# A change to a kernel

A Trainium2 kernel in raw Bass. Each change is traced through the code before it is run; then its result is given, and at the end why.

## The inputs

From the reference program:

~~~python
kernel_name = 'mk_gnn_resnorm_d4_gnn_r64_6b2bac'
~~~

The reference program's inputs, by name, type and shape:

~~~text
x: float32 [128, 768]
src: int32 [2048]
dst: int32 [2048]
edge_attr_32: float32 [2048, 32]
edge_type_3: int32 [2048]
node_type_6: int32 [128]
L0_gnn_W1: float32 [768, 6144]
L0_gnn_a_src1: float32 [8, 768]
L0_gnn_a_dst1: float32 [8, 768]
L0_gnn_b1: float32 [6144]
L0_gnn_W2: float32 [6144, 768]
L0_gnn_a_src2: float32 [1, 768]
L0_gnn_a_dst2: float32 [1, 768]
L0_gnn_b2: float32 [768]
L1_gnn_W_type: float32 [6, 768, 768]
L1_gnn_b_type: float32 [6, 768]
L1_gnn_msg_W1: float32 [1536, 768]
L1_gnn_msg_b1: float32 [768]
L1_gnn_msg_W2: float32 [768, 768]
L1_gnn_msg_b2: float32 [768]
L1_gnn_edge_W1: float32 [32, 192]
L1_gnn_edge_b1: float32 [192]
L1_gnn_edge_W2: float32 [192, 1]
L1_gnn_edge_b2: float32 [1]
L1_gnn_agg_W1: float32 [768, 768]
L1_gnn_agg_b1: float32 [768]
L1_gnn_agg_W2: float32 [768, 768]
L1_gnn_agg_b2: float32 [768]
L1_gnn_out_W: float32 [768, 768]
L1_gnn_out_b: float32 [768]
L1_gnn_ln_g: float32 [768]
L1_gnn_ln_b: float32 [768]
L2_gnn_W1: float32 [768, 2048]
L2_gnn_a1_src: float32 [4, 512]
L2_gnn_a1_dst: float32 [4, 512]
L2_gnn_b1: float32 [2048]
L2_gnn_W2: float32 [2048, 768]
L2_gnn_a2_src: float32 [1, 768]
L2_gnn_a2_dst: float32 [1, 768]
L2_gnn_b2: float32 [768]
L3_gnn_W1: float32 [3, 768, 768]
L3_gnn_q1: float32 [768, 4]
L3_gnn_k1: float32 [768, 4]
L3_gnn_b1: float32 [768]
L3_gnn_W2: float32 [3, 768, 768]
L3_gnn_q2: float32 [768, 1]
L3_gnn_k2: float32 [768, 1]
L3_gnn_b2: float32 [768]
~~~

## The kernel

This version passes the check below. Parts that the changes do not touch are left out, as marked.

~~~python
from contextlib import ExitStack
import concourse.bass as bass
from concourse import mybir
F32 = mybir.dt.float32
F32R = mybir.dt.float32r
BF16 = mybir.dt.bfloat16
F16 = mybir.dt.float16
I32 = mybir.dt.int32
U32 = mybir.dt.uint32
ALU = mybir.AluOpType
ACT = mybir.ActivationFunctionType
P = 128
D = 768
KT = D // P
HALF = D // 2
E = 2048
ET = E // P
EA = 32
H4 = D // 4
TYPES = 6
REL = 3
H0 = 8
H2 = 4
C2 = 512
H3 = 4
C3 = D // H3
SLOPE = 0.2
EPS = 1e-5
TINY = 1e-16
BIG = 1e30
RAW = 8
PIECED = 2
PARTS = 4
FIRST = 2
LAG = 2
CHUNK = 3 * D
NB = H0 * KT + H2 * (C2 // P) + 2 * KT
def build(nc, io, out):
    ctx = ExitStack()
    with ctx:
        def sb(name, shape, dt=F32):
            return ctx.enter_context(nc.sbuf_tensor(name, shape, dt))
        def ps(name):
            return ctx.enter_context(nc.psum_tensor(name, [P, 2, 512], F32))
        def sem(name):
            return ctx.enter_context(nc.semaphore(name))
        chunks = []
        def tiles(w):
            return w.rearrange("(k p) n -> p k n", p=P)
        def add(view):
            chunks.append(view)
            return len(chunks) - 1
# ... lines 53 to 81 left out
        L3W = {}
# ... lines 83 to 87 left out
        N = len(chunks)
        SPLIT = [(L0W1[FIRST, 0], h) for h in range(2)]
# ... lines 90 to 95 left out
        X = sb("X", [P, D])
# ... lines 97 to 99 left out
        G = sb("G", [P, 6, D])
        Hs = sb("Hs", [P, 2, D])
        tmp = sb("tmp", [P, 3, D])
        elT = sb("elT", [P, 3, D])
        bias = sb("bias", [P, 6, D])
        ident = sb("ident", [P, P])
        ones = sb("ones", [P, P])
        iota = sb("iota", [P, REL * P], I32)
        iota16 = sb("iota16", [P, REL * P], F16)
        iotap = sb("iotap", [P, 1], I32)
        cnt3 = sb("cnt3", [P, REL, P])
        far3 = sb("far3", [P, REL, P])
        cnt = sb("cnt", [P, P])
        far = sb("far", [P, P])
        att = sb("att", [P, 3, P])
        tyb = sb("tyb", [P, P], I32)
        biasT = sb("biasT", [P, NB])
        idx = sb("idx", [P, 3, ET], I32)
        idf = sb("idf", [P, 2, ET])
        tyo = sb("tyo", [TYPES, P])
        sewr = sb("sewr", [1, P])
        ew = sb("ew", [P, ET])
        ewhl = sb("ewhl", [P, ET, 2], F32R)
        sew = sb("sew", [P, 1])
        eb2 = sb("eb2", [P, 1])
        alph = sb("alph", [P, 2, 4])
        red = sb("red", [P, 2])
        low3 = sb("low3", [P, 2])
        inv3 = sb("inv3", [P, H3 + 1])
        qk = sb("qk", [P, KT, 8])
        qkn = sb("qkn", [P, 10, REL])
        st = sb("st", [P, 2, 6])
        mv = sb("mv", [P, 4])
        neghalf = sb("neghalf", [P, 1])
        pq = parts[:, 0:4 * D].rearrange("p (a b) -> p a b", a=4)
        el = parts[:, 4 * D:8 * D].rearrange("p (a b) -> p a b", a=4)
        oh = parts[:, 8 * D:8 * D + 2 * ET * P].rearrange("p (t j n) -> p t j n", t=ET, j=2)
        ohe = parts[:, 8 * D + 2 * ET * P:8 * D + 3 * ET * P].rearrange("p (t n) -> p t n", t=ET)
        whi = parts[:, 0:2 * CHUNK].rearrange("p (s k c) -> p s k c", s=PARTS, k=3)
        wlo = parts[:, 2 * CHUNK:4 * CHUNK].rearrange("p (s k c) -> p s k c", s=PARTS, k=3)
        xhi = parts[:, 4 * CHUNK:4 * CHUNK + D]
        xlo = parts[:, 4 * CHUNK + D:4 * CHUNK + 2 * D]
        ohk = bias[:, 0:4, :].rearrange("p a b -> p (a b)").bitcast(BF16).rearrange("p (t n) -> p t n", t=ET)
        ohd = bias[:, 4:6, :].rearrange("p a b -> p (a b)")[:, 0:ET * P // 2].bitcast(BF16).rearrange("p (t n) -> p t n", t=ET)
        eW1 = bias[:, 5, D - 2 * H4:D - H4]
        eW2 = bias[:, 5, D - H4:D]
        ejunk = bias[:, 5, 0:H4]
        ea = lay[:, 0, 0:ET * EA].rearrange("p (t c) -> p t c", t=ET)
        hid = G[:, 0:4, :].rearrange("p a b -> p (a b)").rearrange("p (t c) -> p t c", t=ET)
        bst = Hs[0:NB, 1, 0:P]
        bty = Hs[0:TYPES, 1, :]
        b2row = elT[0:1, 0, :]
        rows = G[:, :, :].rearrange("p a b -> p (a b)").bitcast(I32)
# ... lines 153 to 157 left out
        HP, AC, TP, SB = (ps(name) for name in ("HP", "AC", "TP", "SB"))
        def two(pair):
            return pair[:, :, 0:HALF]
        def ea_T(q):
            if q < 3:
                return lay[:, 1:3, :].rearrange("p a b -> p (a b)")[:, q * 512:(q + 1) * 512]
            return elT[:, 2, 0:512]
        def gather_pair(t):
            return (TP, HP, SB)[t % 3]
        def hidden_bank(n):
            return (TP if n < 6 else SB)[:, n % 2, :]
        def cols(buf):
            return buf.rearrange("p (h n) -> p h n", h=2)
        def half(buf, h):
            return buf[:, h * HALF:(h + 1) * HALF]
        def block_of(pair, c):
            return pair[:, c // 3, (c % 3) * P:(c % 3 + 1) * P]
        def three(ap):
            return ap.rearrange("p (k n) -> p k n", n=P)
# ... lines 177 to 179 left out
        def ev(name):
            if name not in made:
                made[name] = sem(name)
            return made[name]
        RN = REL * P
        def by_parity(buf, v):
            return buf[:, v % 2 * RN:(v % 2 + 1) * RN]
        def score3(v):
            return by_parity(Hs[:, 1, :], v)
        def weight3(v):
            return by_parity(tmp[:, 2, :], v)
        def weight3_T(v):
            return by_parity(Hs[:, 0, :], v)
        def bank3(v, j):
            return (SB, AC)[v % 2][:, j, 0:RN]
        G0, G0F, G2, G2F = 0, H0, H0 + 1, H0 + 1 + H2
        NG = G2F + 1
        FINALS = (G0F, G2F)
        def width(g):
            return C2 if G2 <= g < G2F else D
        def inner(g):
            return g if g <= G0F else g - 1
        def arow(g):
            return [G[:, 2 * (g % 3) + j, 0:width(g)] for j in range(2)]
        def hbuf(g):
            return Hs[:, g % 2, 0:width(g)]
        def dot_of(g, j):
            return alph[:, g % 2, j:j + 1]
        def hbank(g):
            return HP[:, g % 2, :]
        def elbuf(g):
            return elT[:, inner(g) % 3, 0:width(g)]
        def lag(g):
            return LAG if g < G0F else H2
        def shape_of(n):
            _, k, c = chunks[n].shape
            return k, c
        def w_of(n):
            k, c = shape_of(n)
            return raw[:, n % RAW, 0:k * c].rearrange("p (k c) -> p k c", k=k)
        def hi_of(k):
            return whi[:, k % PARTS, :, :]
        def lo_of(k):
            return wlo[:, k % PARTS, :, :]
        def half_of(k):
            n, h = SPLIT[k]
            return w_of(n)[:, :, h * HALF:(h + 1) * HALF]
        def chunk_part(n):
            return 0 if n in [L0W1[i, 0] for i in range(H0)] + [L3W[y, r, 0] for y in (1, 2) for r in range(REL)] else 1
        def first_halves(k):
            return sum(1 for n, h in SPLIT[:k + 1] if h == 0)
        block = ctx.enter_context(nc.Block())
        BIAS_SLOT = {"L0_gnn_b2": 0, "L1_gnn_msg_b1": 1, "L1_gnn_out_b": 3, "L1_gnn_ln_g": 2, "L1_gnn_ln_b": 4,
                     "L2_gnn_b2": 1, "L3_gnn_b2": 0, "L3_gnn_b1": 5}
        def bc(v):
            return v.partition_broadcast(P)
        def bias_of(name):
            return bias[:, BIAS_SLOT[name], :]
        @block.sync
        def _(sp):
            def chunk(n):
                if n < PIECED:
                    for j in range(3):
                        sp.dma_start(w_of(n)[:, j, :], chunks[n][:, j, :]).then_inc(raw_landed[n % RAW] if j == 2 else ev(f"piece{n}{j}"), 16)
                    return
                if n >= RAW:
                    sp.wait_ge(used, n - RAW + 1)
                sp.dma_start(w_of(n), chunks[n]).then_inc(raw_landed[n % RAW], 16)
            def load_bias(name):
                sp.dma_start(bias_of(name), bc(io[name])).then_inc(ev("ld_" + name), 16)
            def load_arow(g):
                if g < G0F:
                    a, b = io["L0_gnn_a_src1"][g], io["L0_gnn_a_dst1"][g]
                elif g == G0F:
                    a, b = io["L0_gnn_a_src2"][0], io["L0_gnn_a_dst2"][0]
                elif g < G2F:
                    a, b = io["L2_gnn_a1_src"][g - G2], io["L2_gnn_a1_dst"][g - G2]
                else:
                    a, b = io["L2_gnn_a2_src"][0], io["L2_gnn_a2_dst"][0]
                src, dst = arow(g)
                sp.dma_start(src, bc(a)).then_inc(ev(f"arow{g}"), 16)
                sp.dma_start(dst, bc(b)).then_inc(ev(f"arow{g}"), 16)
            def rows_of(name):
                return io[name].rearrange("(a n) -> a n", n=P)
# ... lines 264 to 333 left out
        def _(pe):
            def wait_chunk(n):
                pe.wait_ge(raw_landed[n % RAW], 16 * (n // RAW + 1))
            def dense(outs, left, n, kts, start, stop, mid=None, halves_out=None):
                k, c = shape_of(n)
                w = w_of(n)
                if n < PIECED:
                    for j, kt in enumerate(kts):
                        if j < 2:
                            pe.wait_ge(ev(f"piece{n}{j}"), 16)
                        else:
                            wait_chunk(n)
                        for o, (a, b) in outs:
                            last = pe.matmul(o, left(kt), w[:, j, a:b], start=start and j == 0, stop=stop and j == k - 1)
                    last.then_inc(used, 1)
                    return
                wait_chunk(n)
                for i, (o, (a, b)) in enumerate(outs):
                    for j, kt in enumerate(kts):
                        if i == len(outs) - 1 and j == k - 1 and mid:
                            mid()
                        last = pe.matmul(o, left(kt), w[:, j, a:b], start=start and j == 0, stop=stop and j == k - 1)
                    if halves_out and i == 0:
                        last.then_inc(ev(halves_out), 1)
                last.then_inc(used, 1)
# ... lines 359 to 372 left out
            def dense_split(pair, n):
                a = chunk_part(n)
                for h in range(2):
                    split_half(pair[:, h, 0:HALF], n, h, a == 0, a == 1)
            def keep_busy(n, bank):
                for _ in range(n):
                    pe.matmul(bank[:, 0:P], ones[:, :], ident[:, :], start=True, stop=True)
            def left_x(kt):
                return xT[:, kt * P:(kt + 1) * P]
            def halves(pair):
                return [(pair[:, h, 0:HALF], (h * HALF, (h + 1) * HALF)) for h in range(2)]
            def transpose_half(k, src, h):
                if k == 0:
                    pe.wait_ge(ev("ld_x"), 16)
                else:
                    pe.wait_ge(ev(f"ts_src{h}"), k)
                for j in range(3):
                    c = (3 * h + j) * P
                    last = pe.transpose(block_of(TP, 3 * h + j), src[:, c:c + P], ident[:, :])
                last.then_inc(ev("ts_out"), 1)
            def transposes(k, src):
                for h in range(2):
                    transpose_half(k, src, h)
            def xt_ready(k, h):
                pe.wait_ge(ev(f"xt{h}"), k + 1)
            def w1(g, a, n, k, mid=None):
                if a == 0 and g not in (G0, G2) and not (g == G2 + 1):
                    pe.wait_ge(ev("h_out"), inner(g) if g < G0F else inner(g) - 1)
                if g in (G0, G2):
                    xt_ready(k, a)
                o = halves(HP) if width(g) == D else [(hbank(g), (0, C2))]
                if (n, 0) in SPLIT:
                    if g == FIRST and a == 0:
                        pe.wait_ge(ev("x_lo"), 1)
                    dense_split(HP, n)
                    return
                dense(o, left_x, n, range(3 * a, 3 * a + 3), a == 0, a == 1, mid)
            def spread(g):
                pe.wait_ge(ev("asrc"), g + 1)
                if inner(g) > 0 or g in FINALS:
                    pe.wait_ge(ev("scored"), g)
                if g in FINALS:
                    for h in range(2):
                        last = pe.matmul(SB[:, 0, 0:P], dot_of(g, 2 * h).broadcast_to((P, P)), ident[:, :],
                                         start=h == 0, stop=h == 1)
                else:
                    last = pe.matmul(SB[:, 0, 0:P], dot_of(g, 0).broadcast_to((P, P)), ident[:, :], start=True, stop=True)
                last.then_inc(ev("spread"), 1)
            def turn(g):
                pe.wait_ge(ev("weights"), g + 1)
                if g == 0:
                    pe.wait_ge(ev("biasT"), 1)
                else:
                    pe.wait_ge(ev("turned_out"), g)
                pe.transpose(SB[:, 1, 0:P], wt, ident[:, :]).then_inc(ev("turned"), 1)
            def aggregate_T(g):
                pe.wait_ge(ev("turned_out"), g + 1)
                if inner(g) > 0:
                    pe.wait_ge(ev("z"), inner(g))
                for k in range(width(g) // P):
                    last = pe.matmul(block_of(TP, k), hbuf(g)[:, k * P:(k + 1) * P], wtT, start=True, stop=True)
                last.then_inc(ev("summed"), 1)
            def w2(g, a, n, first, final, mid=None):
                if a == 0 and g == 0:
                    pe.wait_ge(ev("cnt_out"), 1)
                if a == 0:
                    pe.wait_ge(ev("elu"), inner(g) + 1)
                k, _ = shape_of(n)
                def left(kt):
                    return elbuf(g)[:, kt * P:(kt + 1) * P]
                dense(halves(AC), left, n, range(k * a, k * a + k), first and a == 0, final and a == 1, mid,
                      "h2_half" if final and a == 1 else None)
            def gat_final(g):
                keep_busy(8, SB[:, 1, :])
                spread(g)
                gat_x(g)
                keep_busy(3, SB[:, 1, :])
                turn(g)
                gat_sum(g)
            def gat_sum(g):
                pe.wait_ge(ev("turned_out"), g + 1)
                pe.wait_ge(ev("final_out"), 2 if g == G0F else 4)
                for h in range(2):
                    pe.matmul(HP[:, h, 0:HALF], wtT, half(hbuf(g), h), start=False, stop=True)\
                      .then_inc(ev("summed_h"), 1)
            def gat_x(g):
                pe.wait_ge(ev("x_biased"), 1 if g == G0F else 2)
                pe.wait_ge(ev("h_out"), inner(g - 1) + 1)
                for h in range(2):
                    pe.matmul(HP[:, h, 0:HALF], ident[:, :], half(X[:, :], h), start=True, stop=False)
            def count_edges():
                pe.wait_ge(ev("onehots"), ET)
                for t in range(ET):
                    last = pe.matmul(AC[:, 0, 0:REL * P], ohd[:, t, :], ohk[:, t, :], start=t == 0, stop=t == ET - 1)
                last.then_inc(ev("counted"), 1)
            def edge_transposes(q):
                if q == 0:
                    pe.wait_ge(ev("ld_edge"), 16 * 5)
                    pe.wait_ge(ev("z"), H0)
                if q >= 2:
                    pe.wait_ge(ev("ea_out"), q - 1)
                for j in range(4):
                    last = pe.transpose(TP[0:EA, q % 2, j * P:(j + 1) * P], ea[:, 4 * q + j, :], ident[:, :])
                last.then_inc(ev("ea_T"), 1)
            def edge_hidden(n):
                if n < 2:
                    pe.wait_ge(ev("ea_out"), ET // 4 - 1 + n)
                    pe.wait_ge(ev("ea_ones"), 2)
                elif n < 6:
                    pe.wait_ge(ev("hid_out"), n - 1)
                for m in range(2):
                    e = (2 * n + m) % 4
                    last = pe.matmul(hidden_bank(n)[:, m * H4:(m + 1) * H4], ea_T(n // 2)[:, e * P:(e + 1) * P], eW1,
                                     start=True, stop=True)
                last.then_inc(ev("edge_hidden"), 1)
# ... lines 488 to 569 left out
            def left_h(kt):
                return hT[:, kt * P:(kt + 1) * P]
# ... lines 572 to 595 left out
            def scatter(s):
                pe.wait_ge(ev("r_hi"), s + 1)
                pe.wait_ge(ev("r_lo"), s + 1)
                for h in range(2):
                    for m in range(2):
                        last = pe.matmul(AC[:, h, 0:HALF], ohe[:, s, :], half(el[:, 2 * (s % 2) + m, :], h),
                                         start=s == 0 and m == 0, stop=s == ET - 1 and m == 1)
                last.then_inc(ev("scattered"), 1)
# ... lines 604 to 685 left out
            keep_busy(12, SB[:, 0, :])
            def product_chunk(pair, layer, r, a):
                if r == 0:
                    pe.wait_ge(ev("x_lo"), 2 * layer + a)
                dense_split(pair, L3W[layer, r, a])
            def last_product(mid):
                for h in range(2):
                    for a in range(2):
                        split_half(HP[:, h, 0:HALF], L3W[1, REL - 1, a], h, a == 0, a == 1)
                    if h == 0:
                        mid()
            def xr_T(r):
                pe.wait_ge(ev("xr_out"), r + 1)
                if r == 0:
                    pe.wait_ge(ev("x_lo"), 3)
                else:
                    pe.wait_ge(ev("xrT_out"), r)
                for k in range(KT):
                    last = pe.transpose(block_of(TP, k), G[:, r, k * P:(k + 1) * P], ident[:, :])
                last.then_inc(ev("xrT"), 1)
            def xr_scores(r):
                pe.wait_ge(ev("xrT_out"), r + 1)
                for k in range(KT):
                    last = pe.matmul(AC[:, 0, r * 8:(r + 1) * 8], G[:, 3, k * P:(k + 1) * P], qk[:, k, :],
                                     start=k == 0, stop=k == KT - 1)
                last.then_inc(ev("qk_dot"), 1)
            def spread3(v):
                pe.wait_ge(ev("qk_out"), 1 if v < H3 else 2)
                if v >= 2:
                    pe.wait_ge(ev("scored3"), v - 1)
                k = H3 + v if v < H3 else 9
                for r in range(REL):
                    last = pe.matmul(bank3(v, 0)[:, r * P:(r + 1) * P], qkn[:, k, r:r + 1].broadcast_to((P, P)), ident[:, :],
                                     start=True, stop=True)
                last.then_inc(ev("spread3"), 1)
            def turn3(v):
                pe.wait_ge(ev("weights3"), v + 1)
                if v >= 2:
                    pe.wait_ge(ev("turned3_out"), v - 1)
                for r in range(REL):
                    last = pe.transpose(bank3(v, 1)[:, r * P:(r + 1) * P], weight3(v)[:, r * P:(r + 1) * P], ident[:, :])
                last.then_inc(ev("turned3"), 1)
            def sum3(v):
                pe.wait_ge(ev("turned3_out"), v + 1)
                h, c = v // 2, (v % 2) * C3
                for r in range(REL):
                    last = pe.matmul(HP[:, h, c:c + C3], weight3_T(v)[:, r * P:(r + 1) * P],
                                     G[:, r, v * C3:(v + 1) * C3], start=r == 0, stop=r == REL - 1)
                last.then_inc(ev("summed3"), 1)
# ... lines 735 to 741 left out
            xr_scores(0)
            pe.wait_ge(ev("xr_out"), 1)
            last_product(lambda: xr_T(1))
            xr_scores(1)
            keep_busy(2, SB[:, 1, :])
            pe.wait_ge(ev("xrT_out"), 2)
            for h in range(2):
                pe.wait_ge(ev("xr_out"), REL + h)
                for k in range(3 * h, 3 * h + 3):
                    last = pe.transpose(block_of(TP, k), G[:, 2, k * P:(k + 1) * P], ident[:, :])
                last.then_inc(ev("xrT"), 1)
            keep_busy(4, SB[:, 1, :])
            for h in range(2):
                pe.wait_ge(ev("xrT_out"), REL + h)
                for k in range(3 * h, 3 * h + 3):
                    last = pe.matmul(AC[:, 0, 16:24], G[:, 3, k * P:(k + 1) * P], qk[:, k, :], start=k == 0, stop=k == KT - 1)
            last.then_inc(ev("qk_dot"), 1)
            keep_busy(4, SB[:, 1, :])
            for v in range(3):
                spread3(v)
            keep_busy(5, TP[:, 0, :])
            turn3(0)
            spread3(3)
            for v in range(1, H3):
                turn3(v)
                sum3(v - 1)
            keep_busy(3, SB[:, 0, :])
            sum3(H3 - 1)
            keep_busy(8, SB[:, 0, :])
            transposes(5, tmp[:, 0, :])
            for r in range(REL - 1):
                for a in range(2):
                    product_chunk((HP, SB)[r], 2, r, a)
            pe.wait_ge(ev("xr_out"), REL + 2)
            for a in range(2):
                xt_ready(4, a)
                dense(halves(HP), left_x, L3W[2, 2, a], range(3 * a, 3 * a + 3), a == 0, a == 1, None, "xr_half" if a else None)
            keep_busy(12, AC[:, 1, :])
            spread3(H3)
            keep_busy(14, AC[:, 1, :])
            turn3(H3)
            keep_busy(4, AC[:, 1, :])
            pe.wait_ge(ev("turned3_out"), H3 + 1)
            for h in range(2):
                for r in range(REL):
                    last = pe.matmul(HP[:, h, 0:HALF], weight3_T(H3)[:, r * P:(r + 1) * P],
                                     half(G[:, r, :], h), start=r == 0, stop=r == REL - 1)
                last.then_inc(ev("summed_h"), 1)
        @block.scalar
        def _(act):
            def xt_half(k, h, dest=xT):
                act.wait_ge(ev("ts_out"), 2 * k + h + 1)
                act.activation(half(dest, h), TP[:, h, 0:HALF], ACT.Copy).then_inc(ev(f"xt{h}"), 1)
            def hi(n, h):
                k = SPLIT.index((n, h))
                act.wait_ge(raw_landed[n % RAW], 16 * (n // RAW + 1))
                if k >= PARTS:
                    if SPLIT[k - PARTS][1] == 0:
                        act.wait_ge(ev("first_half"), first_halves(k - PARTS))
                    else:
                        act.wait_ge(used, SPLIT[k - PARTS][0] + 1)
                act.activation(hi_of(k), half_of(k), ACT.Copy).then_inc(ev("hi_made"), 1)
            def x_hi(k):
                for h in range(2):
                    act.wait_ge(ev("ts_out"), 2 * k + h + 1)
                    act.activation(half(xhi, h), TP[:, h, 0:HALF], ACT.Copy).then_inc(ev("x_hi"), 1)
            def expo(g):
                act.wait_ge(ev("lowest"), g + 1)
                act.activation(wt, sc, ACT.Exp, bias=red[:, 0:1], scale=-1.0).then_inc(ev("exped"), 1)
            def turned_out(g):
                act.wait_ge(ev("turned"), g + 1)
                if g:
                    if g in FINALS or g - 1 not in FINALS:
                        act.wait_ge(ev("summed"), inner(g) if g not in FINALS else inner(g - 1) + 1)
                    else:
                        act.wait_ge(ev("summed_h"), 2)
                act.activation(wtT, SB[:, 1, 0:P], ACT.Copy).then_inc(ev("turned_out"), 1)
            def h_out(g, n):
                act.wait_ge(used, n + 1)
                if g == 1:
                    act.wait_ge(ev("bst"), 1)
                if g in (G2, G2 + 1):
                    act.wait_ge(ev("typed_half"), 1)
                    act.wait_ge(ev("summed_h"), 2)
                elif inner(g) >= 2:
                    act.wait_ge(ev("summed"), inner(g) - 1)
                o, i = (cols(hbuf(g)), two(HP)) if width(g) == D else (hbuf(g), hbank(g))
                act.activation(o, i, ACT.Copy).then_inc(ev("h_out"), 1)
            def final_out(g, n):
                f = 0 if g == G0F else 1
                act.wait_ge(ev("summed"), inner(g - 1) + 1)
                for h in range(2):
                    if h == 0:
                        act.wait_ge(ev("h2_half"), f + 1)
                    else:
                        act.wait_ge(used, n + 1)
                    act.activation(half(hbuf(g), h), AC[:, h, 0:HALF], ACT.Copy).then_inc(ev("final_out"), 1)
            def elu_exp(g):
                act.wait_ge(ev("zmin"), inner(g) + 1)
                c = width(g)
                act.activation(tmp[:, 1, 0:c], tmp[:, 1, 0:c], ACT.Exp).then_inc(ev("elu_exp"), 1)
            def ea_out(q):
                act.wait_ge(ev("ea_T"), q + 1)
                act.activation(ea_T(q)[0:EA, :], TP[0:EA, q % 2, :], ACT.Copy).then_inc(ev("ea_out"), 1)
            def hid_out(n):
                act.wait_ge(ev("edge_hidden"), n + 1)
                if n == 0:
                    act.wait_ge(ev("dots"), H0)
                act.activation(hid[:, 2 * n:2 * n + 2, :], hidden_bank(n)[:, 0:2 * H4].rearrange("p (t c) -> p t c", t=2), ACT.Relu)\
                   .then_inc(ev("hid_out"), 1)
            def edge_weights():
                act.wait_ge(ev("ew_dot"), 1)
                act.wait_ge(ev("eb2_neg"), 1)
                act.activation(ew[:, :], ew[:, :], ACT.Exp, bias=eb2[:, 0:1], scale=-1.0).then_inc(ev("ew_exp"), 1)
            for j, name in enumerate(("dst", "src", "edge_type_3")):
                act.dma_start(idx[:, j, :], io[name].rearrange("(p t) -> p t", t=ET)).then_inc(ev("ld_idx"), 16)
            def hi_chunk(n):
                for h in range(2):
                    hi(n, h)
            xt_half(0, 0)
            act.wait_ge(ev("xt1"), 1)
            act.wait_ge(ev("xt0"), 1)
            act.activation(xhi, xT[:, :], ACT.Copy).then_inc(ev("x_hi"), 1)
            h_out(0, L0W1[0, 1])
            act.wait_ge(ev("bst"), 1)
            act.activation(biasT[:, :], SB[:, 1, 0:NB], ACT.Copy).then_inc(ev("biasT"), 1)
            expo(0)
            turned_out(0)
# ... lines 870 to 911 left out
            act.wait_ge(ev("ew_done"), 1)
            act.activation(ewhl[:, :, 0], ew[:, :], ACT.Copy).then_inc(ev("ew_hi"), 1)
            act.wait_ge(ev("sew_row"), 1)
            act.activation(sewr[:, :], TP[0:1, 0, 0:P], ACT.Copy).then_inc(ev("sew_row_out"), 1)
            act.wait_ge(ev("typed_half"), 1)
            act.activation(half(hT, 0), AC[:, 0, 0:HALF], ACT.Copy).then_inc(ev("hT"), 1)
            act.wait_ge(used, L1T[TYPES - 1, 1] + 1)
            act.activation(half(hT, 1), AC[:, 1, 0:HALF], ACT.Copy).then_inc(ev("hT"), 1)
            act.wait_ge(used, L1M[1] + 1)
            act.activation(cols(pq[:, 0, :]), two(HP), ACT.Copy).then_inc(ev("pq_hi"), 1)
            for h in range(2):
                act.wait_ge(ev("q_sum"), h + 1)
                act.activation(half(pq[:, 2, :], h), half(tmp[:, 2, :], h), ACT.Copy).then_inc(ev("pq_hi"), 1)
            for t in range(ET):
                act.wait_ge(ev("gathered"), t + 1)
# ... lines 927 to 931 left out
                if t >= 2:
                    act.wait_ge(ev("scattered"), t - 1)
                act.activation(el[:, 2 * (t % 2), :], tmp[:, t % 2, :], ACT.Copy).then_inc(ev("r_hi"), 1)
            act.wait_ge(ev("scattered"), ET)
            act.wait_ge(ev("r_lo"), ET)
            act.activation(half(tmp[:, 0, :], 0), AC[:, 0, 0:HALF], ACT.Copy).then_inc(ev("ts_src0"), 1)
            xt_half(2, 0, xm[0])
            for h in range(2):
                if h == 0:
                    act.wait_ge(ev("product0"), 1)
                else:
                    act.wait_ge(used, L1D["msg_W2", 1] + 1)
                act.activation(half(xm[1], h), SB[:, h, 0:HALF], ACT.Copy).then_inc(ev("chain0"), 1)
            for h in range(2):
                if h == 0:
# ... lines 947 to 973 left out
            def xrT_out(r):
                act.wait_ge(ev("xrT"), r + 1)
                if r:
                    act.wait_ge(ev("qk_dot"), r)
                act.activation(cols(G[:, 3, :]), two(TP), ACT.Copy).then_inc(ev("xrT_out"), 1)
            def exp3(v):
                act.wait_ge(ev("lowest3"), v + 1)
                if v >= 2:
                    act.wait_ge(ev("turned3"), v - 1)
                act.activation(weight3(v), score3(v), ACT.Exp, bias=low3[:, v % 2:v % 2 + 1], scale=-1.0).then_inc(ev("exped3"), 1)
            def turned3_out(v):
                act.wait_ge(ev("turned3"), v + 1)
                if v >= 2:
                    act.wait_ge(ev("summed3"), v - 1)
                act.activation(weight3_T(v), bank3(v, 1), ACT.Copy).then_inc(ev("turned3_out"), 1)
            x_hi(4)
            for a in range(2):
                for h in range(2):
                    hi(L3W[1, 1, a], h)
            for r in range(REL - 1):
                act.wait_ge(used, L3W[1, r, 1] + 1)
                if r == 0:
                    act.wait_ge(ev("dots"), NG)
                act.activation(cols(G[:, r, :]), two((HP, SB)[r]), ACT.Copy).then_inc(ev("xr_out"), 1)
                if r == 0:
                    xrT_out(0)
# ... lines 1000 to 1004 left out
            for h in range(2):
                if h == 0:
                    act.wait_ge(ev("first_half"), first_halves(SPLIT.index((L3W[1, 2, 1], 0))))
                else:
                    act.wait_ge(used, L3W[1, 2, 1] + 1)
                act.activation(half(G[:, 2, :], h), HP[:, h, 0:HALF], ACT.Copy).then_inc(ev("xr_out"), 1)
                if h == 0:
                    xrT_out(1)
            for h in range(2):
                act.wait_ge(ev("xrT"), REL + h)
                if h == 0:
                    act.wait_ge(ev("qk_dot"), 2)
                act.activation(half(G[:, 3, :], h), TP[:, h, 0:HALF], ACT.Copy).then_inc(ev("xrT_out"), 1)
            exp3(0)
            exp3(1)
            for v in range(H3):
                turned3_out(v)
                if v + 2 < H3:
                    exp3(v + 2)
                if v < H3 - 1:
                    hi(L3W[2, 0, v // 2], v % 2)
            hi(L3W[2, 0, 1], 1)
            for h in range(2):
                act.wait_ge(ev("zmin3"), h + 1)
                act.activation(half(tmp[:, 1, :], h), half(tmp[:, 1, :], h), ACT.Exp).then_inc(ev("elu_exp3"), 1)
            x_hi(5)
            for h in range(2):
                act.wait_ge(ev("x_lo"), 4 + h)
                act.activation(half(xT[:, :], h), TP[:, h, 0:HALF], ACT.Copy).then_inc(ev(f"xt{h}"), 1)
            for a in range(2):
                for h in range(2):
                    hi(L3W[2, 1, a], h)
            for r in range(REL):
                if r < REL - 1:
                    act.wait_ge(used, L3W[2, r, 1] + 1)
                    act.activation(cols(G[:, r, :]), two((HP, SB)[r % 2]), ACT.Copy).then_inc(ev("xr_out"), 1)
                    continue
                for h in range(2):
                    if h == 0:
                        act.wait_ge(ev("xr_half"), 1)
                    else:
                        act.wait_ge(used, L3W[2, r, 1] + 1)
                    act.activation(half(G[:, r, :], h), (HP, SB)[r % 2][:, h, 0:HALF], ACT.Copy).then_inc(ev("xr_out"), 1)
            exp3(H3)
            turned3_out(H3)
        @block.vector
        def _(dve):
            count = {}
            def done(ins, name, by=1):
                count[name] = count.get(name, 0) + by
                ins.then_inc(ev(name), by)
                dve.wait_ge(ev(name), count[name])
            def step(ins):
                done(ins, "vector_step")
            def lo(n, h):
                k = SPLIT.index((n, h))
                dve.wait_ge(ev("hi_made"), k + 1)
                dve.tensor_tensor(lo_of(k), half_of(k), hi_of(k).bitcast(F32), ALU.subtract).then_inc(ev("lo_made"), 1)
            def x_lo(k):
                for h in range(2):
                    dve.wait_ge(ev("x_hi"), 2 * k - 7 + h + 1)
                    dve.tensor_tensor(half(xlo, h), TP[:, h, 0:HALF], half(xhi, h).bitcast(F32), ALU.subtract).then_inc(ev("x_lo"), 1)
            def dots(g):
                dve.wait_ge(ev(f"arow{g}"), 32)
                c = width(g)
                if g in FINALS:
                    for h in range(2):
                        dve.wait_ge(ev("final_out"), (2 if g == G2F else 0) + h + 1)
                        for j in range(2):
# ... lines 1074 to 1086 left out
            def scores(g):
                dve.wait_ge(ev("spread"), g + 1)
                done(dve.tensor_scalar(sc, SB[:, 0, 0:P], -1.0, dot_of(g, 1), ALU.mult, ALU.subtract), "scored")
                step(dve.scalar_tensor_tensor(sc, sc, SLOPE, sc, ALU.mult, ALU.min))
                done(dve.tensor_tensor_reduce(sc, sc, far[:, :], 1.0, 3e38, ALU.add, ALU.min, red[:, 0:1]), "lowest")
            def weights(g):
                dve.wait_ge(ev("exped"), g + 1)
                total = dve.tensor_tensor_reduce(wt, wt, cnt[:, :], 1.0, 0.0, ALU.mult, ALU.add, red[:, 1:2])
                step(total)
                if g >= G2:
                    step(dve.tensor_scalar(red[:, 1:2], red[:, 1:2], TINY, None, ALU.add))
                step(dve.reciprocal(red[:, 1:2], red[:, 1:2]))
                done(dve.tensor_scalar(wt, wt, red[:, 1:2], None, ALU.mult), "weights")
# ... lines 1100 to 1115 left out
            def elu_end(g):
                dve.wait_ge(ev("elu_exp"), inner(g) + 1)
                if inner(g) >= 3:
                    prior = L0W2[g - 3, 1] if g < G0F else (L0W2[inner(g) - 3, 1] if inner(g) - 3 < H0 else L2W2[0, 1])
                    dve.wait_ge(used, prior + 1)
                c = width(g)
                done(dve.scalar_tensor_tensor(elbuf(g), tmp[:, 1, 0:c], -1.0, tmp[:, 0, 0:c], ALU.add, ALU.max), "elu")
            def stats_half(h, src, bank=None):
                dve.bn_stats(st[:, h, :], half(src, h) if bank is None else bank).then_inc(ev("vector_step"), 1)
                count["vector_step"] += 1
            def stats_end(k):
                dve.wait_ge(ev("vector_step"), count["vector_step"])
                step(dve.bn_aggr(mv[:, 0:2], st[:, :, :].rearrange("p a b -> p (a b)")))
                done(dve.tensor_scalar(mv[:, 2:3], mv[:, 1:2], EPS, None, ALU.add), "variance")
                dve.wait_ge(ev("rstd"), k + 1)
            def norm_x(k, last=False, summed=False):
                stats_end(k)
                for h in range(2):
                    src = HP[:, h, 0:HALF] if summed else half(X[:, :], h)
                    ins = dve.tensor_scalar(half(X[:, :], h), src, mv[:, 0:1], mv[:, 3:4], ALU.subtract, ALU.mult)
                    done(ins, "normed" if last else f"ts_src{h}")
            def sum_stats(f):
                for h in range(2):
                    dve.wait_ge(ev("summed_h"), 2 * f + h + 1)
                    stats_half(h, None, HP[:, h, 0:HALF])
            def xt_half(k, dest=xT):
                dve.wait_ge(ev("ts_out"), 2 * k + 2)
                dve.tensor_copy(half(dest, 1), TP[:, 1, 0:HALF]).then_inc(ev("xt1"), 1)
            def add_bias(name, k):
                dve.wait_ge(ev("ld_" + name), 16)
                dve.wait_ge(ev("ts_out"), 2 * k + 2)
                done(dve.tensor_tensor(X[:, :], X[:, :], bias_of(name), ALU.add), "x_biased")
            def residual(f, inv):
                for h in range(2):
                    dve.wait_ge(ev("summed_h"), 2 * f + h + 1)
                    step(dve.scalar_tensor_tensor(half(X[:, :], h), HP[:, h, 0:HALF], inv, half(X[:, :], h), ALU.mult, ALU.add))
                    stats_half(h, X[:, :])
            def edge_counts():
                dve.wait_ge(ev("counted"), 1)
                done(dve.tensor_copy(cnt3[:, :, :].rearrange("p r n -> p (r n)"), AC[:, 0, 0:REL * P]), "cnt_out")
                step(dve.tensor_tensor(cnt[:, :], ident[:, :], cnt3[:, 0, :], ALU.add))
                for r in range(1, REL):
                    step(dve.tensor_tensor(cnt[:, :], cnt[:, :], cnt3[:, r, :], ALU.add))
                step(dve.tensor_scalar(far[:, :], cnt[:, :], 0.5, BIG, ALU.is_lt, ALU.mult))
            def edge_logits():
                dve.wait_ge(ev("hid_out"), ET // 2)
                for t in range(ET):
                    ins = dve.tensor_tensor_reduce(ejunk, hid[:, t, :], eW2, 1.0, 0.0, ALU.mult, ALU.add, ew[:, t:t + 1])
                    if t == ET - 1:
                        done(ins, "ew_dot")
                    else:
                        step(ins)
            def edge_weights():
                dve.wait_ge(ev("ew_exp"), 1)
                step(dve.tensor_scalar(ew[:, :], ew[:, :], 1.0, None, ALU.add))
                done(dve.reciprocal(ew[:, :], ew[:, :]), "ew_done")
            def by_rel(buf):
                return buf.rearrange("p (r n) -> p r n", r=REL)
            def scores3(v):
                dve.wait_ge(ev("spread3"), v + 1)
                s, q = score3(v), v if v < H3 else 8
                done(dve.scalar_tensor_tensor(by_rel(s), by_rel(bank3(v, 0)), -1.0,
                                              qkn[:, q, :].unsqueeze(2).broadcast_to((P, REL, P)), ALU.mult, ALU.subtract), "scored3")
                step(dve.scalar_tensor_tensor(s, s, SLOPE, s, ALU.mult, ALU.min))
                done(dve.tensor_tensor_reduce(s, s, far3[:, :, :].rearrange("p r n -> p (r n)"), 1.0, 3e38, ALU.add, ALU.min,
                                              low3[:, v % 2:v % 2 + 1]), "lowest3")
            def weights3(v):
                dve.wait_ge(ev("exped3"), v + 1)
                w, total = weight3(v), inv3[:, v:v + 1]
                done(dve.tensor_tensor_reduce(w, w, cnt3[:, :, :].rearrange("p r n -> p (r n)"), 1.0, 0.0, ALU.mult, ALU.add,
                                              total), "weights3")
            def inverses(v0, v1):
                total = inv3[:, v0:v1]
                step(dve.tensor_scalar(total, total, TINY, None, ALU.add))
                step(dve.reciprocal(total, total))
# ... lines 1191 to 1199 left out
            def lo_chunk(n):
                for h in range(2):
                    lo(n, h)
# ... lines 1203 to 1246 left out
            def masked(t, h):
                if t == 0:
                    dve.wait_ge(ev("ts_out"), 2 + h + 1)
                    x = TP[:, h, 0:HALF]
                else:
                    x = half(xT[:, :], h)
                dve.scalar_tensor_tensor(three(half(xm[t % 2], h)), tyb[:, :].unsqueeze(1).broadcast_to((P, 3, P)), float(t),
                                         three(x), ALU.is_equal, ALU.mult).then_inc(ev("xm"), 1)
            def edge_onehots(t):
                for j in range(2):
                    ins = dve.tensor_scalar(oh[:, t:t + 4, j, :], rowT[j][:, t:t + 4, :], iotap[:, 0:1], None, ALU.is_equal)
                ins.then_inc(ev("oh_made"), 4)
# ... lines 1259 to 1265 left out
            for t in range(ET):
                dve.tensor_scalar(ohe[:, t, :], iota[:, 0:P], idf[:, 0, t:t + 1], None, ALU.is_equal).then_inc(ev("ohe_made"), 1)
            edge_weights()
            dve.wait_ge(ev("ew_hi"), 1)
            dve.tensor_tensor(ewhl[:, :, 1], ew[:, :], ewhl[:, :, 0].bitcast(F32), ALU.subtract).then_inc(ev("ew_split"), 1)
            for t in range(2, TYPES):
                dve.wait_ge(used, L1T[t - 2, 1] + 1)
# ... lines 1273 to 1285 left out
            dve.wait_ge(ev("pq_hi"), 1)
            dve.tensor_tensor(cols(pq[:, 1, :]), two(HP), cols(pq[:, 0, :].bitcast(F32)), ALU.subtract).then_inc(ev("pq_lo"), 1)
            dve.wait_ge(ev("ld_L1_gnn_msg_b1"), 16)
            for h in range(2):
# ... lines 1290 to 1370 left out
            done(dve.tensor_copy(qkn[:, 0:8, :], AC[:, 0, 0:REL * 8].rearrange("p (r c) -> p c r", r=REL)), "qk_out")
# ... lines 1372 to 1375 left out
                weights3(v)
            inverses(0, H3)
            dve.wait_ge(ev("ld_L3_gnn_b1"), 16)
            for h in range(2):
                for v in (2 * h, 2 * h + 1):
                    dve.wait_ge(ev("summed3"), 2 * h + 2)
                    c = v % 2 * C3
                    step(dve.scalar_tensor_tensor(tmp[:, 0, v * C3:(v + 1) * C3], HP[:, h, c:c + C3], inv3[:, v:v + 1],
                                                  bias[:, BIAS_SLOT["L3_gnn_b1"], v * C3:(v + 1) * C3], ALU.mult, ALU.add))
                done(dve.tensor_scalar(half(tmp[:, 1, :], h), half(tmp[:, 0, :], h), 0.0, None, ALU.min), "zmin3")
                if h == 0:
                    lo(L3W[2, 0, 0], 0)
            for h in range(2):
                dve.wait_ge(ev("elu_exp3"), h + 1)
                done(dve.scalar_tensor_tensor(half(tmp[:, 0, :], h), half(tmp[:, 1, :], h), -1.0, half(tmp[:, 0, :], h),
                                              ALU.add, ALU.max), f"ts_src{h}")
            x_lo(5)
            lo(L3W[2, 0, 0], 1)
            for h in range(2):
                lo(L3W[2, 0, 1], h)
            for a in range(2):
                for h in range(2):
                    lo(L3W[2, 1, a], h)
            dve.wait_ge(ev("ld_qk2"), 32)
            for r in range(REL):
                if r < REL - 1:
                    dve.wait_ge(ev("xr_out"), REL + r + 2)
                    for j in range(2):
                        step(dve.tensor_tensor_reduce(Hs[:, 1, :], G[:, r, :], G[:, 4 + j, :], 1.0, 0.0, ALU.mult, ALU.add,
                                                      qkn[:, 8 + j, r:r + 1]))
                    continue
                for h in range(2):
                    dve.wait_ge(ev("xr_out"), REL + r + 2 + h)
                    for j in range(2):
                        step(dve.tensor_tensor_reduce(half(Hs[:, 1, :], h), half(G[:, r, :], h), half(G[:, 4 + j, :], h), 1.0, 0.0,
                                                      ALU.mult, ALU.add, alph[:, 0, 2 * h + j:2 * h + j + 1]))
                done(dve.tensor_tensor(qkn[:, 8:10, r], alph[:, 0, 0:2], alph[:, 0, 2:4], ALU.add), "qk_out")
            scores3(H3)
            weights3(H3)
            inverses(H3, H3 + 1)
            residual(2, inv3[:, H3:H3 + 1])
            norm_x(4, last=True)
        @block.gpsimd
        def _(pool):
            def power(k):
                pool.wait_ge(ev("variance"), k + 1)
                pool.tensor_tensor(mv[:, 3:4], mv[:, 2:3], neghalf[:, :], ALU.pow).then_inc(ev("rstd"), 1)
            pool.memset(ident[:, :], 0.0).then_inc(ev("pool_step"), 1)
            pool.memset(ones[:, :], 1.0).then_inc(ev("consts"), 1)
            pool.iota(iota[:, :], pattern=[[1, REL * P]], base=0, channel_multiplier=0).then_inc(ev("consts"), 1)
            pool.iota(iotap[:, :], pattern=[[0, 1]], base=0, channel_multiplier=1).then_inc(ev("consts"), 1)
            pool.memset(neghalf[:, :], -0.5).then_inc(ev("consts"), 1)
            pool.wait_ge(ev("pool_step"), 1)
            pool.affine_select(out=ident[:, :], in_=ident[:, :], compare_op=ALU.not_equal, fill=1.0, base=0,
                               pattern=[[-1, P]], channel_multiplier=1).then_inc(ev("consts"), 1)
            pool.memset(eW1, 0.0).then_inc(ev("edge_zeros"), 1)
            pool.memset(lay[:, 1:3, :], 0.0).then_inc(ev("ea_zeros"), 1)
            pool.wait_ge(ev("ea_zeros"), 1)
            pool.memset(lay[EA:EA + 1, 1:3, :], 1.0).then_inc(ev("ea_ones"), 1)
            pool.wait_ge(used, L0W2[5, 1] + 1)
            pool.memset(elT[EA:EA + 1, 2, 0:512], 1.0).then_inc(ev("ea_ones"), 1)
            for k in range(5):
                power(k)
INPUTS = ["x", "src", "dst", "edge_attr_32", "edge_type_3", "node_type_6",
          "L0_gnn_W1", "L0_gnn_a_src1", "L0_gnn_a_dst1", "L0_gnn_b1", "L0_gnn_W2", "L0_gnn_a_src2", "L0_gnn_a_dst2", "L0_gnn_b2",
# ... lines 1441 to 1445 left out
def kernel(**inputs):
# ... lines 1447 to 1451 left out
    for name in INPUTS:
        a = np.ascontiguousarray(inputs[name])
        arrays[name + "_dram"] = a
        io[name] = nc.dram_tensor(name + "_dram", a.shape, mybir.dt.from_np(a.dtype), kind="ExternalInput").ap()
    out = nc.dram_tensor("out_dram", (P, D), F32, kind="ExternalOutput").ap()
# ... lines 1457 to 1460 left out
~~~

## The check

Each version is built for the chip and then run in the instruction-level simulator with its race detector on. The run must end, and the outputs must be finite and agree with the reference within bounds. A version can fail by a data race, a semaphore race, a deadlock, NaN or inf, wrong values, a read of memory that it has not written, or a refusal by the build. The simulator fills memory that was never written with NaN and refuses most reads of bytes that still belong to an earlier tile. The race detector takes semaphore waits and drains, with what follows from them, as order. Queue order serves between TensorE's matmuls and transposes, except in the row-tile case below; on another engine it does not order a compute instruction's write after an earlier compute instruction's read, whatever the distance. It also counts as data races, when nothing orders them, two engines on one PSUM bank and 32-partition quadrant, reads included; two matmuls from different row tiles of one tiling mode into one bank and quadrant; and two Pool instructions in which different Q7 cores both read or both write the same 16 partitions, the cores being counted from each operand's start partition. A wait on an engine's compute instruction covers its earlier compute instructions. Most reads of SBUF or PSUM bytes last written under another tensor's name are refused, padding included.

## Change 1, to the kernel above

~~~diff
--- before.py
+++ after.py
@@ -125,6 +125,7 @@
         alph = sb("alph", [P, 2, 4])
         red = sb("red", [P, 2])
         low3 = sb("low3", [P, 2])
+        run3 = sb("run3", [P, 8])
         inv3 = sb("inv3", [P, H3 + 1])
         qk = sb("qk", [P, KT, 8])
         qkn = sb("qkn", [P, 10, REL])
@@ -772,21 +773,40 @@
             for r in range(REL - 1):
                 for a in range(2):
                     product_chunk((HP, SB)[r], 2, r, a)
+            def spread2(r0, r1, bank, n):
+                pe.wait_ge(ev("qk_out"), n)
+                for r in range(r0, r1):
+                    last = pe.matmul(bank[:, (r - r0) * P:(r - r0 + 1) * P], qkn[:, 9, r:r + 1].broadcast_to((P, P)), ident[:, :],
+                                     start=True, stop=True)
+                last.then_inc(ev("spread2"), 1)
+            def turn2(r0, r1, bank, n):
+                pe.wait_ge(ev("weights2"), n)
+                for r in range(r0, r1):
+                    last = pe.transpose(bank[:, (r - r0) * P:(r - r0 + 1) * P], weight3(H3)[:, r * P:(r + 1) * P], ident[:, :])
+                last.then_inc(ev("turned2"), 1)
+            def sum2(r0, r1, pair, h, n):
+                pe.wait_ge(ev("turned2_out"), n)
+                for r in range(r0, r1):
+                    last = pe.matmul(pair[:, h, 0:HALF], weight3_T(H3)[:, r * P:(r + 1) * P], half(G[:, r, :], h),
+                                     start=r == r0, stop=r == r1 - 1)
+                last.then_inc(ev("early_sum" if r0 == 0 else "summed_h"), 1)
             pe.wait_ge(ev("xr_out"), REL + 2)
-            for a in range(2):
-                xt_ready(4, a)
-                dense(halves(HP), left_x, L3W[2, 2, a], range(3 * a, 3 * a + 3), a == 0, a == 1, None, "xr_half" if a else None)
-            keep_busy(12, AC[:, 1, :])
-            spread3(H3)
-            keep_busy(14, AC[:, 1, :])
-            turn3(H3)
-            keep_busy(4, AC[:, 1, :])
-            pe.wait_ge(ev("turned3_out"), H3 + 1)
-            for h in range(2):
-                for r in range(REL):
-                    last = pe.matmul(HP[:, h, 0:HALF], weight3_T(H3)[:, r * P:(r + 1) * P],
-                                     half(G[:, r, :], h), start=r == 0, stop=r == REL - 1)
-                last.then_inc(ev("summed_h"), 1)
+            xt_ready(4, 0)
+            dense(halves(HP), left_x, L3W[2, 2, 0], range(0, 3), True, False)
+            spread2(0, 2, AC[:, 0, :], 3)
+            xt_ready(4, 1)
+            dense(halves(HP), left_x, L3W[2, 2, 1], range(3, 6), False, True, None, "xr_half")
+            turn2(0, 2, AC[:, 1, :], 1)
+            keep_busy(2, SB[:, 1, :])
+            sum2(0, 2, TP, 0, 1)
+            spread2(2, 3, SB[:, 0, :], 4)
+            sum2(0, 2, TP, 1, 1)
+            keep_busy(5, SB[:, 1, :])
+            turn2(2, 3, SB[:, 1, :], 2)
+            keep_busy(2, AC[:, 1, :])
+            pe.wait_ge(ev("xr_out"), REL + 5)
+            for h in range(2):
+                sum2(2, 3, HP, h, 2)
         @block.scalar
         def _(act):
             def xt_half(k, h, dest=xT):
@@ -1039,14 +1059,23 @@
                     act.wait_ge(used, L3W[2, r, 1] + 1)
                     act.activation(cols(G[:, r, :]), two((HP, SB)[r % 2]), ACT.Copy).then_inc(ev("xr_out"), 1)
                     continue
+                act.wait_ge(ev("lowest2"), 1)
+                act.activation(weight3(H3)[:, 0:2 * P], score3(H3)[:, 0:2 * P], ACT.Exp, bias=run3[:, 0:1], scale=-1.0)\
+                   .then_inc(ev("exped2"), 1)
                 for h in range(2):
                     if h == 0:
                         act.wait_ge(ev("xr_half"), 1)
                     else:
                         act.wait_ge(used, L3W[2, r, 1] + 1)
                     act.activation(half(G[:, r, :], h), (HP, SB)[r % 2][:, h, 0:HALF], ACT.Copy).then_inc(ev("xr_out"), 1)
-            exp3(H3)
-            turned3_out(H3)
+            act.wait_ge(ev("turned2"), 1)
+            act.activation(weight3_T(H3)[:, 0:2 * P], AC[:, 1, 0:2 * P], ACT.Copy).then_inc(ev("turned2_out"), 1)
+            act.wait_ge(ev("lowest2"), 2)
+            act.activation(weight3(H3)[:, 2 * P:RN], score3(H3)[:, 2 * P:RN], ACT.Exp, bias=run3[:, 3:4], scale=-1.0)\
+               .then_inc(ev("exped2"), 1)
+            act.activation(run3[:, 5:6], run3[:, 0:1], ACT.Exp, bias=run3[:, 3:4], scale=-1.0).then_inc(ev("rescale"), 1)
+            act.wait_ge(ev("turned2"), 2)
+            act.activation(weight3_T(H3)[:, 2 * P:RN], SB[:, 1, 0:P], ACT.Copy).then_inc(ev("turned2_out"), 1)
         @block.vector
         def _(dve):
             count = {}
@@ -1397,23 +1426,49 @@
                 for h in range(2):
                     lo(L3W[2, 1, a], h)
             dve.wait_ge(ev("ld_qk2"), 32)
-            for r in range(REL):
-                if r < REL - 1:
-                    dve.wait_ge(ev("xr_out"), REL + r + 2)
-                    for j in range(2):
-                        step(dve.tensor_tensor_reduce(Hs[:, 1, :], G[:, r, :], G[:, 4 + j, :], 1.0, 0.0, ALU.mult, ALU.add,
-                                                      qkn[:, 8 + j, r:r + 1]))
-                    continue
-                for h in range(2):
-                    dve.wait_ge(ev("xr_out"), REL + r + 2 + h)
-                    for j in range(2):
-                        step(dve.tensor_tensor_reduce(half(Hs[:, 1, :], h), half(G[:, r, :], h), half(G[:, 4 + j, :], h), 1.0, 0.0,
-                                                      ALU.mult, ALU.add, alph[:, 0, 2 * h + j:2 * h + j + 1]))
-                done(dve.tensor_tensor(qkn[:, 8:10, r], alph[:, 0, 0:2], alph[:, 0, 2:4], ALU.add), "qk_out")
-            scores3(H3)
-            weights3(H3)
-            inverses(H3, H3 + 1)
-            residual(2, inv3[:, H3:H3 + 1])
+            junk3 = tmp[:, 0, :]
+            for r in range(REL - 1):
+                dve.wait_ge(ev("xr_out"), REL + r + 2)
+                for j in range(2):
+                    ins = dve.tensor_tensor_reduce(junk3, G[:, r, :], G[:, 4 + j, :], 1.0, 0.0, ALU.mult, ALU.add, qkn[:, 8 + j, r:r + 1])
+                    if r and j:
+                        done(ins, "qk_out")
+                    else:
+                        step(ins)
+            low, total, late, lowest, late_total, scale, inv, early_scale = (run3[:, i:i + 1] for i in range(8))
+            def scores2(n, r0, r1, bank, low):
+                dve.wait_ge(ev("spread2"), n)
+                s = score3(H3)[:, r0 * P:r1 * P]
+                step(dve.scalar_tensor_tensor(s.rearrange("p (r n) -> p r n", n=P), bank[:, 0:(r1 - r0) * P].rearrange("p (r n) -> p r n", n=P),
+                                              -1.0, qkn[:, 8, r0:r1].unsqueeze(2).broadcast_to((P, r1 - r0, P)), ALU.mult, ALU.subtract))
+                step(dve.scalar_tensor_tensor(s, s, SLOPE, s, ALU.mult, ALU.min))
+                return dve.tensor_tensor_reduce(s, s, far3[:, r0:r1, :].rearrange("p r n -> p (r n)"), 1.0, 3e38, ALU.add, ALU.min, low)
+            def weights2(n, r0, r1, total):
+                dve.wait_ge(ev("exped2"), n)
+                w = weight3(H3)[:, r0 * P:r1 * P]
+                done(dve.tensor_tensor_reduce(w, w, cnt3[:, r0:r1, :].rearrange("p r n -> p (r n)"), 1.0, 0.0, ALU.mult, ALU.add, total),
+                     "weights2")
+            done(scores2(1, 0, 2, AC[:, 0, :], low), "lowest2")
+            weights2(1, 0, 2, total)
+            r = REL - 1
+            for h in range(2):
+                dve.wait_ge(ev("xr_out"), REL + r + 2 + h)
+                for j in range(2):
+                    step(dve.tensor_tensor_reduce(half(junk3, h), half(G[:, r, :], h), half(G[:, 4 + j, :], h), 1.0, 0.0,
+                                                  ALU.mult, ALU.add, alph[:, 0, 2 * h + j:2 * h + j + 1]))
+            done(dve.tensor_tensor(qkn[:, 8:10, r], alph[:, 0, 0:2], alph[:, 0, 2:4], ALU.add), "qk_out")
+            step(scores2(2, 2, 3, SB[:, 0, :], late))
+            done(dve.tensor_tensor(lowest, low, late, ALU.min), "lowest2")
+            weights2(2, 2, 3, late_total)
+            dve.wait_ge(ev("rescale"), 1)
+            step(dve.scalar_tensor_tensor(total, total, scale, late_total, ALU.mult, ALU.add))
+            step(dve.tensor_scalar(total, total, TINY, None, ALU.add))
+            step(dve.reciprocal(inv, total))
+            step(dve.tensor_tensor(early_scale, scale, inv, ALU.mult))
+            for h in range(2):
+                dve.wait_ge(ev("early_sum"), h + 1)
+                step(dve.scalar_tensor_tensor(half(X[:, :], h), TP[:, h, 0:HALF], early_scale, half(X[:, :], h), ALU.mult, ALU.add))
+            residual(2, inv)
             norm_x(4, last=True)
         @block.gpsimd
         def _(pool):
~~~

### Trace

1. Hunks in diff order.
   - SBUF: `run3 = sb("run3", [P, 8])`, 32 bytes per partition.
   - PE tail: `spread3(H3)`, `turn3(H3)` and the closing sum go. `spread2`, `turn2` and `sum2` arrive, working on AC, SB, TP and HP, with semaphores `qk_out`, `spread2`, `weights2`, `turned2`, `turned2_out`, `early_sum`, `summed_h`. The chunk L3W[2,2,1] now comes after a spread.
   - ACT tail: `exp3(H3)` and `turned3_out(H3)` are replaced by two exps, a rescale exp and two copies, with `lowest2`, `exped2`, `rescale`, `turned2`.
   - DVE tail: junk moves from `Hs[:, 1, :]` to `tmp[:, 0, :]`. Scores and weights run in two groups (relations 0 and 1, then 2), and `qk_out` is incremented twice.

2. `run3` adds 32 bytes. The total cannot be formed, because some allocations are left out; growth is small. Columns by first writer: 0 `low`, 1 `total`, 2 `late`, 3 `lowest`, 4 `late_total`, 5 `scale` (ACT), 6 `inv`, 7 `early_scale`. Each is written by a printed line that precedes its reads.

3. Values of `xr_out`. Layer 1: r=0 gives 1, r=1 gives 2, the two halves of r=2 give 3 and 4. Layer 2: r=0 gives 5, r=1 gives 6, the halves give 7 and 8. PE waits `REL + 2` = 5 before rewriting HP, so the r=0 evacuation is finished. DVE waits 5 and 6, then 7 and 8. The PE wait `REL + 5` = 8 stands before the last sums into HP. These agree.

4. Does junk in `tmp[:, 0, :]` overwrite a live operand? Its last PE readers are `transposes(5, tmp[:, 0, :])`, which increment `ts_out`. ACT `x_hi(5)` waits for `ts_out` and increments `x_hi`; DVE `x_lo(5)` waits for `x_hi`. The junk writes come after `x_lo(5)` in DVE's program, and those waits order the transposes before them. DVE's own last accesses to this buffer went through `done`, which waits. No conflict.

5. Now `qk_out`. PE after the first chunk: `spread2(0, 2, AC[:, 0, :], 3)`, whose first line is `pe.wait_ge(ev("qk_out"), n)`, so it needs 3. Later, `spread2(2, 3, SB[:, 0, :], 4)` needs 4. The increments on printed lines:
   - `done(dve.tensor_copy(qkn[:, 0:8, :], ...), "qk_out")`, at body indentation, once: 1.
   - In the new loop `for r in range(REL - 1)`: r=0, j=0 goes to `step`; r=0, j=1 has r falsy, `step`; r=1, j=0 `step`; r=1, j=1 goes to `done(ins, "qk_out")`: 2.
   - After the late dots, `done(dve.tensor_tensor(qkn[:, 8:10, r], ...), "qk_out")`: 3.

   `done` has `by=1`, so each adds one.

6. Could a left-out line supply one more? Test against the kernel before the change. `spread3(v)` waits for `1 if v < H3 else 2`. For v=0 it reads `qkn[:, 4, ...]`, which the `tensor_copy` writes; if an unseen increment had come earlier, the wait for 1 could be met before that copy, and nothing printed between the last `qk_dot` and `spread3(0)` on PE waits for DVE's copy otherwise. For v=4 it reads `qkn[:, 9, ...]`, written finally by the old `tensor_tensor` that raised `qk_out`. If the count had been 2 already, that read would be unordered, since the only other wait there is `scored3` at 3, from long before. The passing code was race-free, so the count is 1 after the copy and 2 after the old final one. The old final increment sat behind `continue` for r=0 and r=1, so it fired once. The count of 1 before the new tail stands.

7. Follow the first wait. PE finishes `dense(..., L3W[2, 2, 0], ...)` and stops in `spread2` with `qk_out` at 2 once DVE has done r=1. It needs 3. DVE next runs `scores2(1, 0, 2, AC[:, 0, :], low)`, whose first line is `dve.wait_ge(ev("spread2"), n)` with n=1. The only increment of `spread2` is at the end of `spread2` on PE. The third `qk_out` increment stands after this wait in DVE's program, so it cannot be reached.

8. ACT at r=2 waits for `lowest2` at 1, which DVE increments only after `scores2` finishes. ACT is stuck too. L3W[2,2,1] sits behind PE's stopped wait, so `xr_half` and `xr_out` 7 and 8 never come. Pool's final `power` waits for `variance`, which needs `norm_x`. The cycle is PE on DVE's third `qk_out`, and DVE on PE's first `spread2`; no schedule breaks it.

9. Is anything met before that point? HP: the first chunk of r=2 opens both banks with start on its first matmul, and nothing else opens HP before the stop. Since PE halts there, the split of the chunk around a spread into AC cannot do harm. DVE's dots for r=0 and r=1 read G rows after their `xr_out` waits and write `qkn[:, 8:10, 0:2]`, each followed by a wait. No race is visible up to the halt.

10. The remaining places, briefly.
    - Early exp computes exp(low − s), and `scale` is exp(lowest − low); `total * scale + late_total` is the right combination.
    - Banks: the AC[:, 0] scores and the AC[:, 1] turn are different banks. SB use follows `xr_out` 6 through `qk_out`, and TP use follows the `xt` waits and DVE's later increments.
    - `early_sum` runs to 1 and 2; `summed_h` to 5 and 6, which `residual(2, inv)` waits for after the four earlier ones.
    - All DVE operands are in SBUF or have one PSUM input, and the ACT outputs are fp32 in SBUF.

    None of these adds a fault.

11. Weighing: the one fault is the pair of `qk_out` thresholds, 3 and 4, where the printed increments reach only 2 before the first spread. It is met on every schedule, before any of the later new accesses run. The forecast is that PE, DVE and ACT wait for ever, and the run ends without finishing. The remaining doubt is an unseen increment of `qk_out`, which step 6 makes unlikely.

Verdict before the run: it deadlocks (chance of passing: 5 in 100).

### Result

The version deadlocked.

~~~text
DeadlockException: Deadlock detected!
simulate(): machine quiescent with 25 timeline(s) still parked — deadlock:
  core 0 I-2174: parked on SemWait { wait: SyncWait { sync_type: semaphore, id: 213, ant_name: Some("qk_out"), wait_mode: sem_ge_imm, wait_value: Some(3), wait_reg: None }, receive_overhead_ns: 29 }
  core 0 I-2705: parked on SemWait { wait: SyncWait { sync_type: semaphore, id: 242, ant_name: Some("lowest2"), wait_mode: sem_ge_imm, wait_value: Some(1), wait_reg: None }, receive_overhead_ns: 8 }
  core 0 I-290: parked on SemWait { wait: SyncWait { sync_type: semaphore, id: 152, ant_name: Some("normed"), wait_mode: sem_ge_imm, wait_value: Some(1), wait_reg: None }, receive_overhead_ns: 0 }
[cut]
~~~

## Trying a fix

Steps 5 and 7 found this: I-2174's `qk_out` wait for 3 is PE's first `spread2`, reached with the count at 2. I-2705, ACT's `lowest2` wait for 1, follows from it. The thresholds must be 2 and 3, matching DVE's existing increments.

~~~diff
--- before.py
+++ after.py
@@ -794,5 +794,5 @@
             xt_ready(4, 0)
             dense(halves(HP), left_x, L3W[2, 2, 0], range(0, 3), True, False)
-            spread2(0, 2, AC[:, 0, :], 3)
+            spread2(0, 2, AC[:, 0, :], 2)
             xt_ready(4, 1)
             dense(halves(HP), left_x, L3W[2, 2, 1], range(3, 6), False, True, None, "xr_half")
@@ -800,5 +800,5 @@
             keep_busy(2, SB[:, 1, :])
             sum2(0, 2, TP, 0, 1)
-            spread2(2, 3, SB[:, 0, :], 4)
+            spread2(2, 3, SB[:, 0, :], 3)
             sum2(0, 2, TP, 1, 1)
             keep_busy(5, SB[:, 1, :])
~~~

The second `qk_out` increment releases the early spread and the third releases the late one, each after its `qkn` columns are written. Behind them, `lowest2`, `exped2`, `weights2`, `turned2` and `turned2_out` advance in a consistent order. The new tail now runs for the first time, so a hidden bank race or a numerical slip could show. The printed waits separate the uses of AC, SB, TP and HP, so passing is likely. Chance of passing: 88 in 100.

The patched version passed the check.

The pass confirms that the last patch cures the deadlock: with waits for 2 and 3 the run ends, and the later part of the new tail, which the halt had kept from running, raised no fault. It was not run on a chip. Each spread waits for the increment that completes the `qkn` columns it reads, so no order is added and no overlap or other part of the change is given up.

## Why change 1 failed

The rule comes from the code: a wait for a count above the total of the increments that can be reached without passing it cannot end. Before the change, `spread3(H3)` waited for 2, and DVE raised that count ahead of `scores3(H3)`, so the increment depended on no spread of the new phase. A chip would likely hang as well: the Trainium skill on debugging hangs gives an unsatisfiable set of semaphore waits as a usual cause.

The trace in hindsight. Steps 5 and 7 decide the case, and they hold. Step 6 inferred from the old `1 if v < H3 else 2` that no left-out line adds an increment, resting partly on the passing code being free of races. The parked wait settles that doubt: an unseen earlier increment would have let PE through. Step 10 cleared the remaining banks and totals by reading alone; the patched version, which differs only in the two thresholds, raised no fault there in the simulator.

To carry over. When a change adds or moves waits or increments of a counting semaphore, recount by hand the value that can be reached before each wait, including conditions such as `if r and j`, and check that no increment that a wait needs sits behind that same wait, directly or through another engine.
